# A change to a kernel

A Trainium2 kernel in Tile. Each change is traced through the code before it is run; then its result is given, and at the end why.

## The inputs

From the reference program:

~~~python
kernel_name = 'mk_adj_resnorm_d4_adj_64_5ca39a'
~~~

The reference program's inputs, by name, type and shape:

~~~text
x: float32 [8, 2048, 64]
adj: float32 [2048, 2048]
L0_gnn_embedding: float32 [2048, 16]
L0_gnn_weight: float32 [16, 3, 64, 64]
L0_gnn_bias: float32 [16, 64]
L1_gnn_H: float32 [2048, 64]
L1_gnn_W: float32 [64, 64]
L1_gnn_W_ind: float32 [64, 64]
L1_gnn_a_node: float32 [64]
L1_gnn_a_gn: float32 [64]
L1_gnn_a_ge: float32 [64]
L1_gnn_fcW: float32 [64, 128]
L1_gnn_fcb: float32 [128]
L1_gnn_av: float32 [128]
L2_gnn_weight_self: float32 [64, 64]
L2_gnn_weight_neighbor: float32 [64, 64]
L2_gnn_bias: float32 [64]
L3_gnn_W: float32 [64, 64]
~~~

## The kernel

This version passes the check below. Parts that the changes do not touch are left out, as marked.

~~~python
from contextlib import ExitStack, contextmanager
import concourse.bass as bass
from concourse import mybir
import concourse.tile as tile
from concourse.masks import make_identity
from concourse._compat import with_exitstack
F32 = mybir.dt.float32
F32R = mybir.dt.float32r
AF = mybir.ActivationFunctionType
ALU = mybir.AluOpType
AX = mybir.AxisListType
PSUM = bass.MemoryType.PSUM
DRAM = bass.MemoryType.DRAM
B, N, C, E, D, K, J = 8, 2048, 64, 64, 16, 3, 128
P = 128
NT = N // P
# ... lines 17 to 25 left out
    def __init__(self, tiles, per=1):
        self.tiles, self.per = tiles, per
# ... lines 28 to 36 left out
def kernel_body(
# ... lines 38 to 42 left out
    emb: bass.AP,
    embt: bass.AP,
    w0: bass.AP,
    bias0: bass.AP,
# ... lines 47 to 50 left out
    a_node: bass.AP,
    a_gn: bass.AP,
    a_ge: bass.AP,
    fcw: bass.AP,
    fcb: bass.AP,
    av: bass.AP,
    w2s: bass.AP,
    w2n: bass.AP,
    bias2: bass.AP,
    w3t: bass.AP,
    out: bass.AP,
):
    nc = tc.nc
    const = ctx.enter_context(tc.tile_pool(name="const", bufs=1))
    ident = const.tile([P, P], F32, tag="ident", name="ident")
    make_identity(nc, ident)
    ones = const.tile([P, P], F32, tag="ones", name="ones")
    nc.vector.memset(ones, 1.0)
    eps_t = const.tile([P, 1], F32, tag="eps", name="eps_t")
    nc.vector.memset(eps_t, EPS)
    flag = const.tile([P, 1], mybir.dt.int32, tag="flag", name="flag")
    cols_of = {
        k: const.tile([P, NT], F32, tag=k, name=k)
        for k in ("s1", "s2", "sdeg", "dinv", "dinv2", "sdinv")
    }
    def buffer(pool, k, name, per=1):
        return Tiles(
            [pool.tile([P, BC], F32, tag=f"b{k}_{t}", name=f"{name}_{t}") for t in range(NT)], per
        )
    def b_view(t2):
        return t2.rearrange("p (b c) -> p b c", b=B)
    def bcast(small):
        return small.unsqueeze(2).to_broadcast([P, B, C])
    def swapped(t2, bq):
        return t2[:, 4 * bq * C:4 * (bq + 1) * C].rearrange("p (l h c) -> p h l c", l=2, h=2)
    def layernorm(ln, r, dst, name, swap=False, mhalf=None):
        r3 = b_view(r)
        s = ln([P, B], "s", f"s_{name}")
        nc.vector.tensor_reduce(s, r3, AX.X, ALU.add)
        nc.vector.scalar_tensor_tensor(
            r3, bcast(s), -1.0 / C, r3, op0=ALU.mult, op1=ALU.add
        )
        sq = ln([P, BC], "sq", f"sq_{name}")
        nc.scalar.activation(sq, r, AF.Square, scale=C ** -0.5)
        var = ln([P, B], "var", f"var_{name}")
        nc.vector.tensor_reduce(var, b_view(sq), AX.X, ALU.add)
        rstd = ln([P, B], "rstd", f"rstd_{name}")
        if mhalf is not None:
            nc.vector.tensor_scalar(var, var, EPS, None, op0=ALU.add)
            nc.gpsimd.tensor_tensor(rstd, var, mhalf, ALU.pow)
        else:
            std = ln([P, B], "std", f"std_{name}")
            nc.scalar.activation(std, var, AF.Sqrt, bias=eps_t)
            nc.vector.reciprocal(rstd, std)
        if not swap:
            nc.vector.tensor_tensor(b_view(dst), r3, bcast(rstd), ALU.mult)
            return
        for bq in range(2):
            nc.vector.tensor_tensor(
                swapped(dst, bq),
                r[:, 4 * bq * C:4 * (bq + 1) * C].rearrange("p (h l c) -> p h l c", h=2, l=2),
                rstd[:, 4 * bq:4 * bq + 4].rearrange("p (h l o) -> p h l o", h=2, o=1)
                .to_broadcast([P, 2, 2, C]),
                ALU.mult,
            )
    def transpose(dst, src):
        nc.tensor.matmul(dst, src, ident, start=True, stop=True, is_transpose=True)
# ... lines 118 to 124 stand in the diff
        for h in range(halves):
            nc.scalar.dma_start(t[h * n:(h + 1) * n], vec.rearrange("(f o) -> f o", o=1))
        return t
    def poly_sum(ps_p, srcs, w_sb, emb_sb, j, ncols, r3):
        for bq in range(2):
            for dq in range(4):
                pp = ps_p.tile([P, 2, 2, 4 * C], F32, tag="pp", name=f"pp_{j}_{bq}_{dq}")
                for pl in range(2):
                    for k, src in enumerate(srcs):
                        for h in range(2):
                            rs = slice(h * 64, (h + 1) * 64)
                            nc.tensor.matmul(
                                pp[:, h, pl, :],
                                src[rs, 2 * bq + pl, ncols],
                                w_sb[rs, k, dq * 4 * C:(dq + 1) * 4 * C],
                                start=k == 0,
                                stop=k == K - 1,
                            )
                ppv = pp.rearrange("p h l (d o) -> p (h l) d o", d=4)
                rb = r3[:, 4 * bq:4 * bq + 4, :]
                for dd in range(4):
                    d = 4 * dq + dd
                    nc.vector.scalar_tensor_tensor(
                        rb, ppv[:, :, dd, :], emb_sb[:, j, d:d + 1], rb,
                        op0=ALU.mult, op1=ALU.add,
                    )
    @contextmanager
    def program_order():
        traced = nc.cur_bb.bb.instructions
        before = traced[-1]
        yield
        start = next(k for k in reversed(range(len(traced))) if traced[k] is before) + 1
        last = {}
        for ins in traced[start:]:
            if ins.engine in (
                mybir.EngineType.PE, mybir.EngineType.DVE, mybir.EngineType.Activation,
                mybir.EngineType.Pool,
            ):
                if ins.engine in last:
                    tc.add_manual_dep(
                        ins, last[ins.engine].name,
                        mybir.DependencyInfo(
                            mybir.DependencyClass.NoSync, mybir.DependencyReason.DATA
                        ),
                        reason="program_order",
                    )
                last[ins.engine] = ins
# ... lines 172 to 182 stand in the diff
        nc.gpsimd.dma_start(pm, hyp.rearrange("(t p) e -> p t e", p=P))
        nc.vector.tensor_scalar(pm, pm, 0.0, None, op0=ALU.is_gt)
        wa = box[0:C, NT * E:NT * E + C]
        nc.gpsimd.dma_start(wa, w1)
        an = box[0:C, NT * E + C:NT * E + 2 * C]
        nc.gpsimd.dma_start(an, a_node.partition_broadcast(C))
        avc = box[:, NT * E + 2 * C:NT * E + 2 * C + 1]
        nc.gpsimd.dma_start(avc, av.rearrange("(f o) -> f o", o=1))
        cnt = box[:, 1200:1200 + NT]
        nc.vector.tensor_reduce(cnt, pm, AX.X, ALU.add)
        part = box[:, 1300:1300 + NT + E + 3]
        nc.vector.memset(part, 0.0)
        nc.vector.tensor_scalar(part[:, 0:NT], cnt, -3.0, 0.0, op0=ALU.add, op1=ALU.max)
        nc.vector.tensor_reduce(
            part[:, NT:NT + E], pm.rearrange("p t e -> p e t"), AX.X, ALU.add
        )
        nc.vector.tensor_scalar(cnt, cnt, 1.0, None, op0=ALU.is_lt)
        nc.vector.tensor_reduce(part[:, NT + E:NT + E + 1], cnt, AX.X, ALU.add)
        nc.vector.scalar_tensor_tensor(
            part[:, NT + E + 1:NT + E + 2], avc, -1.0, avc, op0=ALU.mult, op1=ALU.max
        )
        sq = part[0:C, NT + E + 2:NT + E + 3]
        nc.vector.tensor_tensor(wa, wa, an, ALU.mult)
        nc.vector.tensor_reduce(sq, wa, AX.X, ALU.add)
        nc.vector.tensor_tensor(sq, sq, sq, ALU.mult)
        tot = tot[:, 0:NT + E + 3]
        nc.tensor.matmul(tot, ones, part, start=True, stop=True)
        good = box[:, 1400:1400 + NT + E + 3]
        for lo, hi, bound, op in (
            (0, NT, 128.5, ALU.is_lt),
            (NT, NT + E, 0.5, ALU.is_gt),
            (NT + E, NT + E + 1, 0.5, ALU.is_lt),
            (NT + E + 1, NT + E + 2, 40.0, ALU.is_lt),
            (NT + E + 2, NT + E + 3, 25.0, ALU.is_lt),
        ):
            nc.vector.tensor_scalar(good[:, lo:hi], tot[:, lo:hi], bound, None, op0=op)
        ok = const.tile([P, 1], F32, tag="ok", name="ok")
        nc.vector.tensor_reduce(ok, good, AX.X, ALU.min)
        return ok
    scr = ctx.enter_context(tc.tile_pool(name="scr", bufs=1, space=DRAM))
    masks = [scr.tile([P, NT, P], F32, tag=f"m{j}", name=f"mask_{j}") for j in range(NT)]
    kept = [scr.tile([P, BC], F32, tag=f"k{j}", name=f"kept_{j}") for j in range(NT)]
    def first_product(own, pre, rawp, mskp, y_hi, y_lo, sb):
        x_hi, x_lo = buffer(own, 0, "x_hi"), buffer(own, 1, "x_lo")
        with tc.tile_pool(name="acc0", bufs=7, space=PSUM) as ps_acc, tc.tile_pool(
            name="sm0", bufs=1, space=PSUM
        ) as ps_s:
# ... lines 230 to 236 stand in the diff
                    j = 4 * g + 2 * h + t
                    nc.scalar.copy(r_(x_hi[:, j, :]), raw[:, t, :])
                    nc.vector.tensor_tensor(
                        r_(x_lo[:, j, :]), raw[:, t, :], x_hi[:, j, :], ALU.subtract
                    )
            for q in range(NQ):
                qc = slice(q * QW, (q + 1) * QW)
                accs = [
                    ps_acc.tile([P, BC], F32, tag="acc", name=f"y1p_{4 * q + jj}")
                    for jj in range(4)
                ]
                kks = [q] + [kk for kk in range(4) if kk != q]
                dg = pre.tile([P, 4, P], F32, tag="dg", name=f"dg_{q}")
                for i, kk in enumerate(kks):
                    for h in range(2):
                        raw = rawp.tile([P, 2, QW], F32, tag="raw", name=f"raw_{q}_{kk}_{h}")
                        nc.sync.dma_start(raw, at[q, kk][:, 2 * h:2 * h + 2, :])
                        if q == 0:
                            split_x(kk, h)
                        m = mskp.tile([P, 2, QW], F32, tag="m", name=f"m_{q}_{kk}_{h}")
                        nc.vector.tensor_scalar(r_(m), raw, 0.0, None, op0=ALU.is_gt)
                        if i == 0:
                            for t in range(2):
                                jj = 2 * h + t
                                nc.vector.tensor_tensor(
                                    dg[:, jj, :], raw[:, t, jj * P:(jj + 1) * P], ident, ALU.mult
                                )
                        for t in range(2):
                            mt = 4 * kk + 2 * h + t
                            for jj in range(4):
                                for part in (x_hi, x_lo):
                                    nc.tensor.matmul(
                                        accs[jj],
                                        r_(m[:, t, jj * P:(jj + 1) * P]),
                                        r_(part[:, mt, :]),
                                        start=i + h + t == 0 and part is x_hi,
                                        stop=i == 3 and h + t == 2 and part is x_lo,
                                    )
                    if i == 0:
                        sp = ps_s.tile([P, QW], F32, tag="sp", name=f"sp_{q}")
                        nc.tensor.matmul(
                            sp, ones, dg.rearrange("p j n -> p (j n)"), start=True, stop=True
                        )
                        nc.scalar.copy(sb[:, qc], sp)
                        sp = ps_s.tile([P, QW], F32, tag="sp", name=f"sc_{q}")
                        for jj in range(4):
                            j = 4 * q + jj
                            nc.tensor.matmul(
                                sp[:, jj:jj + 1], sb[0:1, j * P:(j + 1) * P], ones[0:1, 0:1],
                                start=True, stop=True,
                            )
                        nc.vector.tensor_copy(cols_of["s1"][:, 4 * q:4 * q + 4], sp[:, 0:4])
                for jj in range(4):
                    j = 4 * q + jj
                    s = cols_of["s1"][:, j:j + 1]
                    nc.scalar.activation(r_(y_hi[:, j, :]), accs[jj], AF.Copy, scale=s)
                    nc.vector.scalar_tensor_tensor(
                        r_(y_lo[:, j, :]), accs[jj], s, y_hi[:, j, :],
                        op0=ALU.mult, op1=ALU.subtract,
                    )
                if q == 0:
                    box = pre.tile([P, 4 * QW], F32, tag="box", name="flagbox")
                    sp = ps_s.tile([P, QW], F32, tag="sp", name="flagp")
                    ok = lists_flag(box, sp)
            nc.vector.tensor_scalar(cols_of["s2"], cols_of["s1"], 2.0, None, op0=ALU.mult)
        return ok
    @with_exitstack
    def layer1(
        stack, own, fcw_sb, fcb_sb, av_sb, x1, h_sb, i_hi, i_lo, kept, mask_tile, times_mask
    ):
# ... lines 307 to 323 left out
        with tc.tile_pool(name="fa", bufs=2) as fa, tc.tile_pool(
            name="ftr", bufs=2, space=PSUM
        ) as ps_tr, tc.tile_pool(name="fmm", bufs=2, space=PSUM) as ps_mm, tc.tile_pool(
            name="fag", bufs=1, space=PSUM
        ) as ps_ag:
# ... lines 329 to 335 left out
            for i, v in enumerate((a_node, a_gn, a_ge)):
                nc.scalar.dma_start(vecs[:, i, :], v.partition_broadcast(P))
# ... lines 338 to 389 left out
            nc.tensor.matmul(
                pb[:, NT:NT + 1], fcw_sb[0:C], ones[0:C, 0:1], start=True, stop=True
# ... lines 392 to 396 left out
            nc.vector.tensor_tensor(fcg_sb, fcb_sb, pb[:, NT:NT + 1], ALU.subtract)
# ... lines 398 to 491 left out
            for h in range(2):
                rs = slice(h * 64, (h + 1) * 64)
                nc.tensor.matmul(fc[:, h, :], fcw_sb[rs], heT[rs], start=True, stop=True)
            th = fa.tile([P, 2, QW], F32, tag="the", name="the", bufs=1)
            nc.scalar.activation(th, fc, AF.Tanh, bias=fcb_sb)
            sp = ps_tr.tile([P, QW], F32, tag="tr", name="sep")
            for b in range(B):
                nc.tensor.matmul(
                    sp[:, b:b + 1], th[:, b % 2, (b // 2) * P:(b // 2 + 1) * P], av_sb,
# ... lines 501 to 541 left out
        def units(j, dst):
# ... lines 543 to 555 left out
            ST = small("ST", f"ST_{j}", (P, P), 3)
# ... lines 557 to 639 left out
            dst[j] = g
# ... lines 641 to 659 left out
        def mix_and_norm(j):
# ... lines 661 to 668 left out
            for i, src in enumerate((g, ind)):
                mv = ps_m.tile([P, BC], F32, tag="m", name=f"trm_{j}_{i}")
                for pr in range(NP):
                    pc = slice(pr * P, (pr + 1) * P)
                    transpose(mv[:, pc], src[:, pc])
# ... lines 674 to 681 left out
                for h in range(2):
                    rs = slice(h * 64, (h + 1) * 64)
                    nc.tensor.matmul(fc[:, h, :], fcw_sb[rs], sT[rs], start=True, stop=True)
                fcs.append(fc)
                yield f"fc{i}"
            nc.scalar.activation(fc, fc, AF.Tanh, bias=fcb_sb)
# ... lines 688 to 691 left out
            for b in range(B):
                nc.tensor.matmul(
                    df[:, b:b + 1], th[:, b % 2, (b // 2) * P:(b // 2 + 1) * P], av_sb,
# ... lines 695 to 725 left out
                nc.scalar.activation(x2[:, j, bc], r[:, bc], AF.Copy, scale=rstd[:, b:b + 1])
            yield "x2"
        g_of, ind_of, dlt_of = {}, {}, {}
        unit = {j: units(j, g_of) for j in range(NT)}
        mixer = {j: mix_and_norm(j) for j in range(NT)}
        product = {j: industry(j) for j in range(NT)}
        first = "sx ST gates tau"
        second = "gp0 z0 exp0 dp t3 e0 w0 gp1 z1 exp1 e1 w1"
        turns = (
            "q.ind u.gp0 u.z0 q.dlt m.xg m.tr0 f.rstd m.sT0 u.exp0 v.sx m.fc0 o.mult m.tr1 u.dp "
            "m.sT1 s.ga p.i u.t3 u.e0 o.r p.i u.w0 u.gp1 v.ST p.i m.th0 s.red o.s m.fc1 u.z1 "
            "p.i o.centre p.i p.i m.th1 u.exp1 m.sub p.i v.gates u.e1 f.x2 v.tau s.g p.i o.sq "
            "u.w1 m.df m.sw o.var"
        )
        def run(who, j, whats):
            for what in whats.split():
                if 0 <= j < NT:
                    got = next(who[j])
                    assert got == what, (j, got, what)
        with program_order():
            run(unit, 0, first)
            run(unit, 0, second)
            run(unit, 1, first)
            for t in range(NT + 3):
                now = {"p": (product, t), "q": (product, t - 1), "u": (unit, t + 1), "v": (unit, t + 2),
                       "s": (unit, t), "m": (mixer, t - 1), "o": (mixer, t - 2),
                       "f": (mixer, t - 3)}
                for turn_ in turns.split():
                    who, what = turn_.split(".")
                    run(*now[who], what)
        return x2
    def layer0(
        own, l0s, rawp, mskp, ps_acc, ps_tr, ps_p, w_sb, emb_sb, bias_sb, sb, bad, deg, y_hi, y_lo, x1
    ):
        raws, msk, terms, resid, norm = {}, {}, {}, {}, {}
        homes = {"xT": (0, 1, 2), "xs": (3, 4), "y1": (5,), "y1T": (6, 7), "r": (8, 9),
                 "y2": (10,), "y2T": (11, 12), "cs": (13, 14), "sq": (15,)}
        turn = {}
        def tile(tag, name, shape=(P, BC), bufs=2):
            if tag not in homes:
                return l0s.tile(list(shape), F32, tag=tag, name=name, bufs=bufs)
            turn[tag] = turn.get(tag, -1) + 1
            home = homes[tag][turn[tag] % len(homes[tag])]
            return own.tile(list(shape), F32, tag=f"b0_{home}", name=name)
        def load_adj(j):
            raws[j] = []
            for h in range(2):
                raw = rawp.tile([P, 8, P], F32, tag="raw", name=f"adj_{j}_{h}")
                for k in range(2):
                    nc.sync.dma_start(
                        raw[:, 4 * k:4 * k + 4, :],
                        at[j // 4, 2 * h + k][:, :, (j % 4) * P:(j % 4 + 1) * P],
                    )
                raws[j].append(raw)
        def load_x(j):
            ncols = slice(j * P, (j + 1) * P)
            xT = tile("xT", f"xT_{j}", (P, NP, P))
            nc.sync.dma_start(xT, xt[:, :, ncols])
            et = tile("et", f"et_{j}", (D, P))
            nc.sync.dma_start(et, embt[:, ncols])
            xs = tile("xs", f"xs_{j}")
            nc.sync.dma_start(xs, xn[ncols, :])
            terms[j] = {"x": xT, "et": et, "xs": xs}
        def mask(j, h):
            m = mskp.tile([P, 8, P], F32, tag="m", name=f"msk_{j}_{h}")
            nc.vector.tensor_scalar(r_(m), raws[j][h], 0.0, None, op0=ALU.is_gt)
            nc.sync.dma_start(masks[j][:, 8 * h:8 * h + 8, :], m)
# ... lines 793 to 799 stand in the diff
            cs = tile("cs", f"cs_{j}_{h}", (P, 4, P))
            nc.gpsimd.tensor_tensor(cs, m[:, 0:4], m[:, 4:8], ALU.add)
            nc.gpsimd.tensor_tensor(cs[:, 0:2], cs[:, 0:2], cs[:, 2:4], ALU.add)
            nc.gpsimd.tensor_tensor(cs[:, 0], cs[:, 0], cs[:, 1], ALU.add)
            msk[j, h, "s"] = ms, cs
        def compare(j, h):
            ms, cs = msk[j, h, "s"]
            nc.vector.scalar_tensor_tensor(
                ms, ms, 1.0, raws[j][h], op0=ALU.mult, op1=ALU.not_equal,
                accum_out=bad[:, 2 * j + h:2 * j + h + 1],
            )
        def first_terms(j):
            y1 = tile("y1", f"y1_{j}")
            nc.gpsimd.tensor_tensor(y1, y_hi[:, j, :], y_lo[:, j, :], ALU.add)
            tr = ps_tr.tile([P, NP, P], F32, tag="tr", name=f"try1_{j}")
            for pr in range(NP):
                transpose(tr[:, pr, :], y1[:, pr * P:(pr + 1) * P])
            y1T = tile("y1T", f"y1T_{j}", (P, NP, P))
            nc.scalar.copy(y1T, tr)
            terms[j]["y1"] = y1T
            bp = ps_tr.tile([P, QW], F32, tag="tr", name=f"bp_{j}")
            nc.tensor.matmul(bp[:, 0:C], terms[j]["et"], bias_sb, start=True, stop=True)
            bn = tile("bn", f"bn_{j}", (P, C))
            nc.scalar.copy(bn, bp[:, 0:C])
            r = tile("r", f"r0_{j}")
            for bq in range(2):
                nc.gpsimd.tensor_tensor(
                    r[:, 4 * bq * C:4 * (bq + 1) * C]
                    .rearrange("p (h l c) -> p h l c", h=2, l=2),
                    swapped(terms[j]["xs"], bq),
                    bn.rearrange("p (h l c) -> p h l c", h=1, l=1).to_broadcast([P, 2, 2, C]),
                    ALU.add,
                )
            resid[j] = r
        def product(j):
            acc = ps_acc.tile([P, BC], F32, tag="acc", name=f"y2p_{j}")
            for mt in range(NT):
                for part in (y_hi, y_lo):
                    nc.tensor.matmul(
                        acc, r_(msk[j, mt // 8][:, mt % 8, :]), r_(part[:, mt, :]),
                        start=mt == 0 and part is y_hi, stop=mt == NT - 1 and part is y_lo,
                    )
                if mt == NT - 1:
                    y2 = tile("y2", f"y2_{j}")
                    nc.scalar.activation(y2, acc, AF.Copy, scale=cols_of["s2"][:, j:j + 1])
                    terms[j]["y2n"] = y2
                yield
        def second_term(j):
            y2 = terms[j]["y2n"]
            tr = ps_tr.tile([P, NP, P], F32, tag="tr", name=f"try2_{j}")
            for pr in range(NP):
                transpose(tr[:, pr, :], y2[:, pr * P:(pr + 1) * P])
            y2T = tile("y2T", f"y2T_{j}", (P, NP, P))
            nc.vector.tensor_tensor(y2T, tr, terms[j]["x"], ALU.subtract)
            terms[j]["y2"] = y2T
        def degrees(j):
            cs = [msk[j, h, "s"][1] for h in range(2)]
            dp = ps_tr.tile([P, QW], F32, tag="tr", name=f"dgp_{j}")
            for h in range(2):
                nc.tensor.matmul(
                    dp[:, 0:1], cs[h][:, 0], ones[:, 0:1], start=h == 0, stop=h == 1
                )
            nc.scalar.copy(deg[:, j:j + 1], dp[:, 0:1])
        def weigh(j, g):
            bq, dq = divmod(g, 4)
            r3 = b_view(resid[j])
            pp = ps_p.tile([P, 2, 2, 4 * C], F32, tag="pp", name=f"pp_{j}_{bq}_{dq}")
            for pl in range(2):
                for k, name in enumerate(("x", "y1", "y2")):
                    for h in range(2):
                        rs = slice(h * 64, (h + 1) * 64)
                        nc.tensor.matmul(
                            pp[:, h, pl, :],
                            terms[j][name][rs, 2 * bq + pl],
                            w_sb[rs, k, dq * 4 * C:(dq + 1) * 4 * C],
                            start=k == 0,
                            stop=k == K - 1,
                        )
            ppv = pp.rearrange("p h l (d o) -> p (h l) d o", d=4)
            rb = r3[:, 4 * bq:4 * bq + 4, :]
            for dd in range(4):
                d = 4 * dq + dd
                nc.vector.scalar_tensor_tensor(
                    rb, ppv[:, :, dd, :], emb_sb[:, j, d:d + 1], rb, op0=ALU.mult, op1=ALU.add
                )
        def normed(j, step):
            r = resid[j]
            if step == 0:
                s = tile("s", f"s_l0_{j}", (P, B))
                nc.vector.tensor_reduce(s, b_view(r), AX.X, ALU.add)
                nc.vector.scalar_tensor_tensor(
                    b_view(r), bcast(s), -1.0 / C, b_view(r), op0=ALU.mult, op1=ALU.add
                )
                sq = tile("sq", f"sq_l0_{j}")
                nc.scalar.activation(sq, r, AF.Square, scale=C ** -0.5)
                norm[j] = sq
            elif step == 1:
                var = tile("var", f"var_l0_{j}", (P, B))
                nc.vector.tensor_reduce(var, b_view(norm[j]), AX.X, ALU.add)
                std = tile("std", f"std_l0_{j}", (P, B))
                nc.scalar.activation(std, var, AF.Sqrt, bias=eps_t)
                norm[j] = std
            else:
                rstd = tile("rstd", f"rstd_l0_{j}", (P, B))
                nc.vector.reciprocal(rstd, norm[j])
                for bq in range(2):
                    nc.vector.tensor_tensor(
                        swapped(x1[:, j, :], bq),
                        r[:, 4 * bq * C:4 * (bq + 1) * C]
                        .rearrange("p (h l c) -> p h l c", h=2, l=2),
                        rstd[:, 4 * bq:4 * bq + 4].rearrange("p (h l o) -> p h l o", h=2, o=1)
                        .to_broadcast([P, 2, 2, C]),
                        ALU.mult,
                    )
                nc.sync.dma_start(kept[j], x1[:, j, :])
        def when(j, f, *args):
            if 0 <= j < NT:
                f(j, *args)
        load_adj(0)
        load_x(0)
        load_adj(1)
        load_x(1)
        for j in range(2):
            for h in range(2):
# ... lines 924 to 974 stand in the diff
            a = pool.tile([P, NT, P], F32, tag="mj", name=f"mj_{name}_{j}")
            nc.sync.dma_start(a, masks[j])
            return a
        def times_mask(acc, a, hi, lo, mt):
            for part in (hi, lo):
                nc.tensor.matmul(
                    acc, r_(a[:, mt, :]), r_(part[:, mt, :]),
                    start=mt == 0 and part is hi, stop=mt == NT - 1 and part is lo,
                )
        def ln_tiles(pool):
            return lambda shape, tag, name: pool.tile(shape, F32, tag=tag, name=name)
        own = top.enter_context(tc.tile_pool(name="own", bufs=1))
# ... lines 987 to 1002 stand in the diff
            ) as ps_acc, tc.tile_pool(name="trs0", bufs=2, space=PSUM) as ps_tr, tc.tile_pool(
                name="pps0", bufs=2, space=PSUM
            ) as ps_p:
                layer0(
                    own, l0s, rawp, mskp, ps_acc, ps_tr, ps_p, w_sb, emb_sb, bias_sb, sb, bad, deg,
                    y_hi, y_lo, x1,
                )
                s1, dinv = cols_of["s1"], cols_of["dinv"]
                nc.vector.tensor_tensor(deg, deg, s1, ALU.mult)
                nc.vector.tensor_scalar(deg, deg, 0.0, None, op0=ALU.max)
                nc.scalar.activation(dinv, deg, AF.Sqrt, bias=ones[:, 0:1])
                nc.vector.reciprocal(dinv, dinv)
                nc.vector.tensor_tensor(cols_of["dinv2"], dinv, dinv, ALU.mult)
                nc.vector.tensor_tensor(cols_of["sdinv"], s1, dinv, ALU.mult)
                nc.vector.tensor_scalar(deg, deg, 1.0, None, op0=ALU.max)
                nc.vector.reciprocal(deg, deg)
                nc.vector.tensor_tensor(cols_of["sdeg"], s1, deg, ALU.mult)
                nc.vector.tensor_reduce(bad[:, 0:1], bad, AX.X, ALU.add)
                sp = ps_tr.tile([P, QW], F32, tag="tr", name="badp")
                nc.tensor.matmul(sp[:, 0:1], ones, bad[:, 0:1], start=True, stop=True)
                nc.vector.tensor_scalar(bad[:, 0:1], sp[:, 0:1], 0.5, None, op0=ALU.is_lt)
                nc.vector.tensor_tensor(bad[:, 0:1], bad[:, 0:1], ok, ALU.mult)
                nc.vector.tensor_scalar(flag, bad[:, 0:1], -1.0, 1.0, op0=ALU.mult, op1=ALU.add)
        h_sb = buffer(own, 0, "h")
        x2 = layer1(
            own, fcw_sb, fcb_sb, av_sb, x1, h_sb, y_hi, y_lo, kept, mask_tile, times_mask
        )
        with tc.tile_pool(name="l2", bufs=2) as l2p, tc.tile_pool(
            name="mj2", bufs=3
        ) as mjp, tc.tile_pool(name="ylo", bufs=1) as ylop, tc.tile_pool(
            name="acc2", bufs=2, space=PSUM
        ) as ps_acc, tc.tile_pool(name="tr2", bufs=2, space=PSUM) as ps_tr, tc.tile_pool(
            name="mm2", bufs=2, space=PSUM
        ) as ps_mm:
            ln = ln_tiles(l2p)
            def x_transposed(x, j, name):
                tr = ps_tr.tile([P, NP, P], F32, tag="tr", name=f"tr_{name}")
                for pr in range(NP):
                    transpose(tr[:, pr, :], x[:, j, pr * P:(pr + 1) * P])
                xT = l2p.tile([P, NP, P], F32, tag="xT", name=f"xT_{name}")
                nc.vector.tensor_copy(xT, tr)
                return xT
            u_hi, u_lo = y_hi, y_lo
            for j in range(NT):
                xT = x_transposed(x2, j, f"l2_{j}")
                for p2 in range(2):
                    mm = ps_mm.tile([P, 2, 2, P], F32, tag="mm", name=f"u_{j}_{p2}")
                    for i in range(2):
                        nc.tensor.matmul(
                            mm[:, i], xT[:, 2 * p2 + i, :], w2_sb, start=True, stop=True
                        )
                    cs = slice(p2 * 256, (p2 + 1) * 256)
                    def pair(t):
                        return t[:, j, cs].rearrange("p (i c) -> p i c", i=2)
                    nc.scalar.copy(r_(pair(u_hi)), mm[:, :, 1, :])
                    nc.vector.tensor_tensor(
                        r_(pair(u_lo)), mm[:, :, 1, :], pair(u_hi), ALU.subtract
                    )
                    nc.vector.tensor_tensor(pair(x2), mm[:, :, 0, :], pair(x2), ALU.add)
                nc.gpsimd.tensor_tensor(
                    b_view(x2[:, j, :]), b_view(x2[:, j, :]),
                    bias2_sb.unsqueeze(1).to_broadcast([P, B, C]), ALU.add,
                )
            v_hi = buffer(own, 1, "v_hi")
            v_lo = buffer(ylop, 0, "v_lo")
            def projected(j):
                xT = x_transposed(x2, j, f"l3_{j}")
                mm = ps_mm.tile([P, BC], F32, tag="mm", name=f"yp_{j}")
                for pr in range(NP):
                    nc.tensor.matmul(
                        mm[:, pr * P:(pr + 1) * P], xT[:, pr, :], w3_sb, start=True, stop=True
# ... lines 1074 to 1108 left out
    def general_program(ctx):
# ... lines 1110 to 1124 left out
        def a_loader(pool):
            held = {}
            def piece(q, kk):
                if (q, kk) not in held:
                    if len(held) == AT_BUFS:
                        del held[next(iter(held))]
                    t = pool.tile([P, 4, QW], F32, tag="at", name=f"at_{q}_{kk}")
# ... lines 1132 to 1144 left out
        with tc.tile_pool(name="gl0", bufs=1) as l0, tc.tile_pool(
            name="gat0", bufs=AT_BUFS
        ) as at0, tc.tile_pool(name="gacc0", bufs=2, space=PSUM) as ps_acc, tc.tile_pool(
            name="gtr0", bufs=2, space=PSUM
        ) as ps_tr, tc.tile_pool(name="gpp0", bufs=2, space=PSUM) as ps_p:
            piece = a_loader(at0)
            w_sb, emb_sb, bias_sb = load_w0(l0)
            y1 = buffer(l0, 0, "y1")
# ... lines 1153 to 1173 left out
            for q in reversed(range(NQ)):
                cols = slice(q * QW, (q + 1) * QW)
                xT = l0.tile([P, NP, QW], F32, tag="xT", name=f"xT_{q}")
                nc.scalar.dma_start(xT, xt[:, :, cols])
                y1T = l0.tile([P, NP, QW], F32, tag="y1T", name=f"y1T_{q}")
                y2T = l0.tile([P, NP, QW], F32, tag="y2T", name=f"y2T_{q}")
# ... lines 1180 to 1197 left out
                for jj in range(4):
                    j = 4 * q + jj
                    ncols = slice(jj * P, (jj + 1) * P)
                    et = lnp.tile([D, P], F32, tag="et", name=f"get_{j}")
                    nc.scalar.dma_start(et, embt[:, j * P:(j + 1) * P])
                    bp = ps_tr.tile([P, QW], F32, tag="tr", name=f"bp_{j}")
                    nc.tensor.matmul(
                        bp[:, 0:C], et, bias_sb, start=True, stop=True
# ... lines 1206 to 1218 left out
                    poly_sum(ps_p, (xT, y1T, y2T), w_sb, emb_sb, j, ncols, r3)
# ... lines 1220 to 1223 left out
        wts = ctx.enter_context(tc.tile_pool(name="gwts", bufs=1))
        def replicated(vec, name):
            col = column(vec, 2, name + "_c", wts)
            t = wts.tile([P, P], F32, tag=name, name=name)
# ... lines 1228 to 1232 left out
        w1_sb = wts.tile([P, 2, P], F32, tag="w1", name="w1_sb")
        block_diag(w1_sb[:, 0, :], w1)
        block_diag(w1_sb[:, 1, :], w1i)
        anode_sb = replicated(a_node, "anode")
        agn_sb = replicated(a_gn, "agn")
        age_sb = wts.tile([P, C], F32, tag="age", name="age_sb")
        nc.scalar.dma_start(age_sb, a_ge.partition_broadcast(P))
        fcw_sb = wts.tile([P, J], F32, tag="fcw", name="fcw_sb")
        for h in range(2):
            nc.scalar.dma_start(fcw_sb[h * 64:(h + 1) * 64], fcw)
        fcb_sb = column(fcb, 1, "fcb", wts)
        av_sb = column(av, 1, "av", wts)
        av_mix = wts.tile([P, 2, 2, P], F32, tag="avmix", name="av_mix")
        nc.gpsimd.memset(av_mix, 0.0)
        for h in range(2):
            s = slice(h * 64, (h + 1) * 64)
            nc.vector.tensor_copy(av_mix[:, 0, h, s], av_sb.to_broadcast([P, 64]))
            nc.vector.tensor_scalar(
                av_mix[:, 1, h, s], av_sb.to_broadcast([P, 64]), -1.0, None, op0=ALU.mult
            )
        summer = wts.tile([P, 63 + P], F32, tag="summer", name="summer")
# ... lines 1254 to 1256 left out
        w2_sb = wts.tile([P, 2, P], F32, tag="w2", name="w2_sb")
        block_diag(w2_sb[:, 0, :], w2s)
        block_diag(w2_sb[:, 1, :], w2n)
        bias2_sb = wts.tile([1, 1, C], F32, tag="bias2", name="bias2_sb")
        nc.scalar.dma_start(bias2_sb, bias2.rearrange("(a b c) -> a b c", a=1, b=1))
        w3_sb = wts.tile([P, P], F32, tag="w3", name="w3_sb")
        block_diag(w3_sb, w3t)
# ... lines 1264 to 1269 left out
        with tc.tile_pool(name="g_h", bufs=1) as hp:
# ... lines 1271 to 1277 left out
            with tc.tile_pool(name="g_l1b", bufs=1) as l1b, tc.tile_pool(
                name="g_l1s", bufs=2
            ) as l1s, tc.tile_pool(name="g_trb", bufs=2, space=PSUM) as ps_tr, tc.tile_pool(
                name="g_mmb", bufs=4, space=PSUM
            ) as ps_mm, tc.tile_pool(name="g_aggb", bufs=1, space=PSUM) as ps_agg:
# ... lines 1283 to 1366 left out
                nc.tensor.matmul(
                    mm, fcw_sb[0:C], heT.rearrange("f r e -> f (r e)"), start=True, stop=True
                )
                te = l1b.tile([P, BC], F32, tag="xa", name="te")
                nc.scalar.activation(te, mm, AF.Tanh, bias=fcb_sb)
                avr = l1s.tile([P, P], F32, tag="avr", name="avr", bufs=1)
                nc.vector.tensor_copy(avr, av_sb.to_broadcast([P, P]))
# ... lines 1374 to 1377 left out
            with tc.tile_pool(name="g_l1c", bufs=2) as l1c, tc.tile_pool(
                name="g_l1t", bufs=2
            ) as l1t, tc.tile_pool(name="g_l1z", bufs=2) as l1z, tc.tile_pool(
                name="g_trc", bufs=2, space=PSUM
            ) as ps_tr, tc.tile_pool(name="g_hb", bufs=2, space=PSUM) as ps_hb, tc.tile_pool(
# ... lines 1383 to 1474 left out
        with tc.tile_pool(name="g_l1e", bufs=2) as l1e, tc.tile_pool(
            name="g_acce", bufs=2, space=PSUM
        ) as ps_acc, tc.tile_pool(name="g_fce", bufs=2, space=PSUM) as ps_fc, tc.tile_pool(
            name="g_dfe", bufs=2, space=PSUM
        ) as ps_df, tc.tile_pool(name="g_tre", bufs=2, space=PSUM) as ps_tr:
            for q in range(NQ):
# ... lines 1481 to 1487 left out
                for pr in range(NP):
# ... lines 1489 to 1501 left out
                    for n, (h, s) in enumerate((h, s) for h in range(2) for s in range(2)):
                        rs = slice(h * 64, (h + 1) * 64)
                        fc = ps_fc.tile([P, QW], F32, tag="fc", name=f"fc_{q}_{pr}_{n}")
                        nc.tensor.matmul(fc, fcw_sb[rs], (ind, g)[s][rs], start=True, stop=True)
                        th = l1e.tile([P, QW], F32, tag="th", name=f"th_{q}_{pr}_{n}")
                        nc.scalar.activation(th, fc, AF.Tanh, bias=fcb_sb)
# ... lines 1508 to 1532 left out
        with tc.tile_pool(name="g_l2", bufs=1) as l2p, tc.tile_pool(
            name="g_acc2", bufs=2, space=PSUM
        ) as ps_acc, tc.tile_pool(name="g_tr2", bufs=2, space=PSUM) as ps_tr, tc.tile_pool(
            name="g_mm2", bufs=4, space=PSUM
        ) as ps_mm:
# ... lines 1538 to 1545 left out
            for j in reversed(range(NT)):
                xT = x_transposed(j, f"l2_{j}")
                us = ps_mm.tile([P, BC], F32, tag="mm", name=f"us_{j}")
                nc.tensor.matmul(
                    us, ones[0:1, :], bias2_sb.to_broadcast([1, B, C]), start=True, stop=False
                )
                for pr in range(NP):
                    nc.tensor.matmul(
                        us[:, pr * P:(pr + 1) * P], xT[:, pr, :], w2_sb[:, 0, :],
# ... lines 1555 to 1557 left out
                for pr in range(NP):
                    nc.tensor.matmul(
                        un[:, pr * P:(pr + 1) * P], xT[:, pr, :], w2_sb[:, 1, :], start=True, stop=True
# ... lines 1561 to 1572 left out
            for j in range(NT):
                xT = x_transposed(j, f"l3_{j}")
                yp = ps_mm.tile([P, BC], F32, tag="mm", name=f"yp_{j}")
                for pr in range(NP):
                    nc.tensor.matmul(
                        yp[:, pr * P:(pr + 1) * P], xT[:, pr, :], w3_sb, start=True, stop=True
# ... lines 1579 to 1598 left out
    needed = nc.values_load(
        flag[0:1, 0:1], min_val=0, max_val=1,
        skip_runtime_bounds_check_because="written as 0 or 1 above",
    )
# ... lines 1603 to 1605 left out
def kernel(**inputs):
# ... lines 1607 to 1612 left out
    laid = {
# ... lines 1614 to 1616 left out
        "emb": g["L0_gnn_embedding"],
        "embt": g["L0_gnn_embedding"].T,
        "w0": g["L0_gnn_weight"].transpose(2, 1, 0, 3).reshape(C, K, D * C),
        "bias0": g["L0_gnn_bias"],
# ... lines 1621 to 1627 left out
        "fcw": g["L1_gnn_fcW"],
        "fcb": g["L1_gnn_fcb"],
        "av": g["L1_gnn_av"],
        "w2s": g["L2_gnn_weight_self"],
        "w2n": g["L2_gnn_weight_neighbor"],
        "bias2": g["L2_gnn_bias"],
        "w3t": g["L3_gnn_W"].T,
# ... lines 1635 to 1642 left out
    args.append(nc.dram_tensor("out_0", (N, BC), F32, kind="ExternalOutput").ap())
# ... lines 1644 to 1647 left out
~~~

## The check

Each version is built for the chip and then run in the instruction-level simulator with its race detector on. The run must end, and the outputs must be finite and agree with the reference within bounds. A version can fail by a data race, a semaphore race, a deadlock, NaN or inf, wrong values, a read of memory that it has not written, or a refusal by the build. The simulator fills memory that was never written with NaN and refuses most reads of bytes that still belong to an earlier tile. Tile gives a tile its slot at its first write; tiles of one tag take their slots in the order in which the code first writes them, while other ready work may be reordered; a deadlock over slots is found when the kernel is built. The race detector takes semaphore waits and drains, with what follows from them, as order. Queue order serves between TensorE's matmuls and transposes, except in the row-tile case below; on another engine it does not order a compute instruction's write after an earlier compute instruction's read, whatever the distance. It also counts as data races, when nothing orders them, two engines on one PSUM bank and 32-partition quadrant, reads included; two matmuls from different row tiles of one tiling mode into one bank and quadrant; and two Pool instructions in which different Q7 cores both read or both write the same 16 partitions, the cores being counted from each operand's start partition. A wait on an engine's compute instruction covers its earlier compute instructions. Most reads of SBUF or PSUM bytes last written under another tensor's name are refused, padding included.

## Change 1, to the kernel above

~~~diff
--- before.py
+++ after.py
@@ -118,7 +118,7 @@
     def block_diag(dst, src):
         nc.gpsimd.memset(dst, 0.0)
         for h in range(2):
-            nc.scalar.dma_start(dst[h * 64:(h + 1) * 64, h * 64:(h + 1) * 64], src)
+            nc.sync.dma_start(dst[h * 64:(h + 1) * 64, h * 64:(h + 1) * 64], src)
     def column(vec, halves, name, pool):
         n = vec.shape[0]
         t = pool.tile([P, 1], F32, tag=name, name=name)
@@ -172,11 +172,11 @@
     def load_w0(pool):
         w_sb = pool.tile([P, K, D * C], F32, tag="w", name="w0_sb")
         for h in range(2):
-            nc.scalar.dma_start(w_sb[h * 64:(h + 1) * 64], w0)
+            nc.sync.dma_start(w_sb[h * 64:(h + 1) * 64], w0)
         emb_sb = pool.tile([P, NT, D], F32, tag="emb", name="emb_sb")
-        nc.scalar.dma_start(emb_sb, emb.rearrange("(t p) d -> p t d", p=P))
+        nc.sync.dma_start(emb_sb, emb.rearrange("(t p) d -> p t d", p=P))
         bias_sb = pool.tile([D, C], F32, tag="bias", name="bias0_sb")
-        nc.scalar.dma_start(bias_sb, bias0)
+        nc.sync.dma_start(bias_sb, bias0)
         return w_sb, emb_sb, bias_sb
     def lists_flag(box, tot):
         pm = box[:, 0:NT * E].rearrange("p (t e) -> p t e", e=E)
@@ -230,7 +230,7 @@
             def split_x(g, h):
                 raw = rawp.tile([P, 2, QW], F32, tag="raw", name=f"xraw_{g}_{h}")
                 lo = g * QW + h * 2 * P
-                nc.scalar.dma_start(
+                nc.sync.dma_start(
                     raw, xn[lo:lo + 2 * P, :].rearrange("(t p) c -> p t c", p=P)
                 )
                 for t in range(2):
@@ -793,7 +793,7 @@
             msk[j, h] = m
         def scaled(j, h):
             m = msk[j, h]
-            ms = tile("ms", f"ms_{j}_{h}", (P, 8, P), 1)
+            ms = tile("ms", f"ms_{j}_{h}", (P, 8, P))
             nc.gpsimd.tensor_tensor(
                 ms, m, sb[:, j * P:(j + 1) * P].unsqueeze(1).to_broadcast([P, 8, P]), ALU.mult
             )
@@ -924,51 +924,63 @@
                 mask(j, h)
         with program_order():
             first_terms(0)
+            scaled(0, 0)
+            scaled(0, 1)
             for _ in product(0):
                 pass
             second_term(0)
-            for j in range(2):
-                for h in range(2):
-                    scaled(j, h)
-                    compare(j, h)
-                degrees(j)
             for j in range(NT + 1):
-                it = product(j + 1) if j + 1 < NT else iter(())
-                when(j + 2, load_adj)
+                first = j == 0
+                if not first:
+                    when(j + 2, load_adj)
                 when(j + 2, load_x)
                 for g in range(8):
                     when(j, weigh, g)
-                    for _ in range((3, 3, 3, 3, 3, 1, 0, 0)[g]):
-                        next(it, None)
                     if g == 0:
                         when(j - 1, normed, 0)
-                        when(j + 1, first_terms)
+                        if first:
+                            compare(0, 0)
+                            compare(0, 1)
+                            load_adj(2)
                     elif g == 1:
                         when(j - 1, normed, 1)
+                        when(j + 1, scaled, 0)
                     elif g == 2:
                         when(j - 1, normed, 2)
+                        when(j + 1, first_terms)
+                    elif g == 3:
+                        if j + 1 < NT:
+                            for _ in product(j + 1):
+                                pass
+                        when(j + 1, compare, 0)
+                        when(j + 1, scaled, 1)
                         when(j + 2, mask, 0)
-                    elif g == 3:
                         when(j + 2, mask, 1)
-                        when(j + 2, scaled, 0)
                     elif g == 5:
-                        when(j + 2, compare, 0)
-                        when(j + 2, scaled, 1)
+                        when(j + 1, compare, 1)
                     elif g == 6:
                         when(j + 1, second_term)
                     elif g == 7:
-                        when(j + 2, compare, 1)
-                        when(j + 2, degrees)
+                        if first:
+                            degrees(0)
+                        when(j + 1, degrees)
     def short_program(top):
         wts = top.enter_context(tc.tile_pool(name="wts", bufs=1))
         fcw_sb = wts.tile([P, J], F32, tag="fcw", name="fcw_sb")
-        for h in range(2):
-            nc.scalar.dma_start(fcw_sb[h * 64:(h + 1) * 64], fcw)
-        fcb_sb = column(fcb, 1, "fcb", wts)
-        av_sb = column(av, 1, "av", wts)
+        fcb_sb = wts.tile([P, 1], F32, tag="fcb", name="fcb_sb")
+        av_sb = wts.tile([P, 1], F32, tag="av", name="av_sb")
         w2_sb = wts.tile([P, 2, P], F32, tag="w2", name="w2_sb")
         bias2_sb = wts.tile([P, C], F32, tag="bias2", name="bias2_sb")
         w3_sb = wts.tile([P, P], F32, tag="w3", name="w3_sb")
+        def load_weights():
+            for h in range(2):
+                nc.sync.dma_start(fcw_sb[h * 64:(h + 1) * 64], fcw)
+            for t, vec in ((fcb_sb, fcb), (av_sb, av)):
+                nc.sync.dma_start(t, vec.rearrange("(f o) -> f o", o=1))
+            block_diag(w2_sb[:, 0, :], w2s)
+            block_diag(w2_sb[:, 1, :], w2n)
+            nc.sync.dma_start(bias2_sb, bias2.partition_broadcast(P))
+            block_diag(w3_sb, w3t)
         big = top.enter_context(tc.tile_pool(name="big", bufs=1))
         y_hi, y_lo = buffer(big, 0, "y_hi"), buffer(big, 1, "y_lo")
         def mask_tile(pool, j, name):
@@ -987,16 +999,13 @@
         with tc.tile_pool(name="l0", bufs=1) as l0, tc.tile_pool(
             name="raw", bufs=4
         ) as rawp, tc.tile_pool(name="msk", bufs=4) as mskp:
-            w_sb, emb_sb, bias_sb = load_w0(l0)
-            block_diag(w2_sb[:, 0, :], w2s)
-            block_diag(w2_sb[:, 1, :], w2n)
-            nc.scalar.dma_start(bias2_sb, bias2.partition_broadcast(P))
-            block_diag(w3_sb, w3t)
             sb = l0.tile([P, N], F32, tag="sb", name="sb")
             bad = l0.tile([P, 2 * NT], F32, tag="bad", name="bad")
             deg = l0.tile([P, NT], F32, tag="deg", name="deg")
             with tc.tile_pool(name="pre", bufs=1) as pre:
                 ok = first_product(own, pre, rawp, mskp, y_hi, y_lo, sb)
+            w_sb, emb_sb, bias_sb = load_w0(l0)
+            load_weights()
             x1 = buffer(own, 1, "x1")
             with tc.tile_pool(name="l0s", bufs=2) as l0s, tc.tile_pool(
                 name="accs0", bufs=2, space=PSUM
~~~

### Trace

1. Hunks in order.
- `block_diag`: the two DMAs move from `nc.scalar` to `nc.sync`.
- `load_w0`: the loads of `w_sb`, `emb_sb` and `bias_sb` move to `nc.sync`.
- `split_x`: the `xn` load into tag "raw" moves to `nc.sync`.
- `scaled`: tile "ms" loses its `1`, so `bufs=2` applies; one more slot of 8*128*4 = 4096 bytes per partition.
- layer0 schedule: the calls `scaled`, `compare`, `degrees`, `product`, `first_terms`, `load_adj` and `mask` are reordered. Tags involved: "raw" (4 slots), "m" (4), "ms" (2), `b0_13` and `b0_14` for "cs", PSUM "tr", "acc", "pp".
- short_program: `load_weights()` fills the `wts` tiles; `load_w0(l0)` and `load_weights()` now run after `first_product`.

2. Queue moves. Are the moved copies legal on the sync queue? They are plain F32 to F32 copies with no cast, accumulate or transpose. By the Trainium skill's page on DMA, plain copies from SP and from ACT are both hardware-generated and run on the same 16 engines. Their order comes from Tile's semaphores, not from the queue. In `block_diag` the memset on Pool and the DMA write the same `dst`, a dependency that Tile tracks. This closes.

3. Weights loaded late. Is any of `fcw_sb`, `fcb_sb`, `av_sb`, `w2_sb`, `bias2_sb`, `w3_sb`, `w_sb`, `emb_sb`, `bias_sb` read before its load? `first_product` takes `own, pre, rawp, mskp, y_hi, y_lo, sb` only. `lists_flag` loads its own `w1`, `a_node` and `av` into `box`. The first readers are `layer0` (`w_sb`, `emb_sb`, `bias_sb`) and then `layer1`, both traced after `load_weights()`. The inline loads of `fcb` and `av` use `vec.rearrange("(f o) -> f o", o=1)` into [128, 1], the form `column` uses with one half; J is 128. This closes.

4. Tag "raw", 4 slots, two tiles per j. `adj_0` and `adj_1` fill them. `load_adj(2)` needs `adj_0` free; its readers are `mask(0, h)` and `compare(0, h)`, both traced before it (`compare(0, 0)`, `compare(0, 1)`, `load_adj(2)` at g 0). At j=1 `load_adj(3)` needs `adj_1` free; `compare(1, 0)` stands at j=0, g 3 and `compare(1, 1)` at g 5. In a middle trip, j=7, `load_adj(9)` follows `compare(7, *)` from trip 6. At j=14 the index 16 is skipped by `when`. No cycle here.

5. Tag "m", 4 slots. `mask(2, 0)` at j=0, g 3 takes the slot of `msk_0_0`. Its readers are `scaled(0, 0)`, `product(0)` and the store to `masks[0]`, all earlier. At j=7, `mask(9, *)` needs `msk_7`, read by `scaled(7, *)` and `product(7)` in trip 6. This closes as well.

6. Tag "ms", 2 slots. `ms_0_0` and `ms_0_1` fill them. `ms_1_0` at j=0, g 1 needs `compare(0, 0)`, traced at g 0. `ms_1_1` at g 3 needs `compare(0, 1)`, also at g 0. `ms_2_0` at j=1, g 1 needs `compare(1, 0)`, from j=0, g 3. The order is sound.

7. Tag "cs", allotted by the same `scaled`. `homes` gives `"cs": (13, 14)`, and `tile` takes `homes[tag][turn[tag] % len(homes[tag])]` from `own`, a pool with `bufs=1`. So `cs_0_0` takes `b0_13`, `cs_0_1` takes `b0_14`, `cs_1_0` takes `b0_13` again and `cs_1_1` takes `b0_14`. Who is the last reader of `cs_0_0`? `degrees(0)`: `cs = [msk[j, h, "s"][1] for h in range(2)]`, read by the matmul `dp[:, 0:1], cs[h][:, 0], ones[:, 0:1]`. Where does it stand now? At `elif g == 7:` under `if first: degrees(0)`. The write of `cs_1_0` is `when(j + 1, scaled, 0)` at g 1 of the same trip, six groups earlier. The removed block ran `degrees(j)` right after the two `scaled(j, h)` calls, so the slot was freed first; that ordering is gone.

8. Could the scheduler move `degrees(0)` ahead and free `b0_13`? The body stands in `with program_order():`, which links every PE instruction to the previous PE one and every Pool instruction to the previous Pool one. On Pool, the first write `nc.gpsimd.tensor_tensor(cs, m[:, 0:4], m[:, 4:8], ALU.add)` of `cs_1_0` comes before `first_terms(1)` at g 2, whose first line is `nc.gpsimd.tensor_tensor(y1, y_hi[:, j, :], y_lo[:, j, :], ALU.add)`. On PE, the transposes of `y1_1` at g 2 come before `product(1)` and before the matmuls of `degrees(0)` at g 7.

9. The circle, spelled out:
- `cs_1_0` on Pool waits for `b0_13`, held by `cs_0_0` until the matmul of `degrees(0)`.
- That PE matmul stands behind the transposes of `first_terms(1)`.
- Those transposes read `y1_1`, written by Pool.
- That Pool write stands behind the first write of `cs_1_0`.

Nothing outside these four can break it, because a tile takes its slot at its first write and the tag has one slot. `cs_1_1` on `b0_14` at g 3 has the same shape: it needs `degrees(0)`, while later `weigh(0, 4..7)` runs first on PE.

10. Is the circle only at the start? At j=1, `scaled(2, 0)` at g 1 needs `degrees(1)`, traced at j=0, g 7 by `when(j + 1, degrees)`. That is earlier, so the steady trips are sound. The fault lies in the first trip alone, where `degrees(0)` was placed after `scaled(1, *)`.

11. Remaining places. `terms` and `y1T` rotate over (6, 7): `y1T_1` at g 2 takes home 7 while `y1T_0` holds 6, so it does not collide. `y1` has one home, 5; `y1_0` is read by transposes traced long before. "r" rotates over (8, 9): `r0_2` at j=1, g 2 needs `normed(0, 2)`, traced just before it at g 2. `xT` has three homes. Space: "ms" grows by 4 KiB; the full pool total is not formed from the printed lines.

12. Weighing. The slot cycle on `b0_13` is certain on every schedule, because the Pool and PE orders are fixed by `program_order` and the slot is single. It shows when the build schedules the instructions, before any simulation could report a race or value. The extra 4 KiB is only a possible refusal. The forecast is a deadlock over slots at the build.

Verdict before the run: it deadlocks (chance of passing: 3 in 100).

### Result

The version deadlocked.

~~~text
DeadlockException: Deadlock detected!
Tile xT_3_1426 (needed by I-1427, InstDMACopy from kernel.py::783) is waiting for a slot of tag 'b0_0' of pool 'own' (bufs=1); all of that tag's slots are held by xT_0_1084.
Tile xT_4_1670 (needed by I-1671, InstDMACopy from kernel.py::783) is waiting for a slot of tag 'b0_1' of pool 'own' (bufs=1); all of that tag's slots are held by xT_1_1096.
Tile xT_5_1914 (needed by I-1915, InstDMACopy from kernel.py::783) is waiting for a slot of tag 'b0_2' of pool 'own' (bufs=1); all of that tag's slots are held by xT_2_1184.
Tile xs_3_1430 (needed by I-1431, InstDMACopy from kernel.py::787) is waiting for a slot of tag 'b0_4' of pool 'own' (bufs=1); all of that tag's slots are held by xs_1_1100.
Tile et_3_1428 (needed by I-1429, InstDMACopy from kernel.py::785) is waiting for a slot of tag 'et' of pool 'l0s' (bufs=2); all of that tag's slots are held by et_1_1098, et_2_1186.
Tile xs_4_1674 (needed by I-1675, InstDMACopy from kernel.py::787) is waiting for a slot of tag 'b0_3' of pool 'own' (bufs=1); all of that tag's slots are held by xs_2_1188.
Tile cs_1_0_1234 (needed by I-1235, InstTensorTensor from kernel.py::801) is waiting for a slot of tag 'b0_13' of pool 'own' (bufs=1); all of that tag's slots are held by cs_0_0_1132.
Tile adj_3_0_1420 (needed by I-1421, InstDMACopy from kernel.py::775) is waiting for a slot of tag 'raw' of pool 'raw' (bufs=4); all of that tag's slots are held by adj_1_0_1090, adj_1_1_1093, adj_2_0_1209, adj_2_1_1212.
If the tiles on a line above must be live at the same time, raise bufs= for their tag or give some of them another tag.
  line 1653, in kernel: with tile.TileContext(nc) as tc:
~~~

## Trying a fix

Step 7 found this fault: `cs_1_0_1234`, needed by I-1235, waits for tag 'b0_13' of pool 'own' (bufs=1), held by `cs_0_0_1132`. The repair must trace `degrees(0)` before `scaled(1, 0)` and before the transposes of `first_terms(1)`; g 0 of the first trip does both.

~~~diff
--- before.py
+++ after.py
@@ -942,4 +942,5 @@
                             compare(0, 0)
                             compare(0, 1)
+                            degrees(0)
                             load_adj(2)
                     elif g == 1:
@@ -962,6 +963,4 @@
                         when(j + 1, second_term)
                     elif g == 7:
-                        if first:
-                            degrees(0)
                         when(j + 1, degrees)
     def short_program(top):
~~~

At g 0 the matmuls of `degrees(0)` need only `cs_0_0`, `cs_0_1` and a "tr" slot, all traced earlier, so `b0_13` and `b0_14` come free before `scaled(1, *)`. Later trips already run `degrees(j + 1)` at g 7, before the next `scaled`. "tr" rotation stays sound, since each copy follows its writer. Remaining risk: space for the second "ms" slot, 4096 bytes per partition, and a race hidden behind the deadlock. Chance of passing: 86 in 100.

The patched version passed the check.

The run confirms that the moved call ends the deadlock; on a chip the patched version was not run. It cures the fault and adds no needless order, giving up only the late place of `degrees(0)` at g 7. Right after `second_term(0)` would serve too. The forecast's "must" is too strict about `scaled(1, 0)`: a place between `scaled(1, 0)` and `first_terms(1)` would also break the circle, since the matmuls of `degrees(0)` would still stand ahead of the transposes on PE. The forecast's "need only" is false: the matmuls also read `ones` and stand behind those of `weigh(0, 0)`.

## Why change 1 failed

The deciding rule is the check's stated one that a tile takes its slot at its first write, here joined to the manual dependencies that `program_order` adds. Before the change, `degrees(j)` ended each trip of the removed loop over `range(2)`, so the first "cs" tiles had had their last read before the next j's `scaled` was traced, and no circle could form.

On a chip. The build stops while the instructions are being ordered, so no program exists and nothing reaches a chip.

The trace in hindsight. The forecast of a deadlock was right, and steps 7 to 9 decided it.

Step 9 has one false addition, "`cs_1_1` on `b0_14` at g 3 has the same shape". In `scaled(1, 1)` the "ms" write precedes the "cs" write, and between g 3 and `degrees(0)` no PE work needs a later Pool result: `weigh(0, 4..7)` and `second_term(1)` depend on PE, DVE, ScalarE, loads and earlier Pool results, and `compare(1, 1)` needs only "ms" from Pool. Taken alone, that wait would end.

Step 11 has a slip too: `terms` is a dictionary and rotates over nothing; of the two names, only the tag "y1T" has the homes (6, 7). Step 3 names too few first readers: `w2_sb`, `bias2_sb` and `w3_sb` are first read in the block after `layer1`, which is also traced after `load_weights()`, so its conclusion holds.

The patched version keeps the second "ms" slot and the steady order, so its pass settles the space doubt of steps 11 and 12 and bears out the soundness claimed in step 10.

To carry over. When calls are reordered under a fixed per-engine order, find for each tag whose slots are all held the last uses of the tiles that hold them, and check that at least one tile's uses do not wait, directly or through other queues, on the new tile's first write or on work queued behind that write. Check a first trip that has its own branches separately from the steady ones.
